# A change to a kernel

A Trainium2 kernel in Tile for eight cores. Each change is traced through the code before it is run; then its result is given, and at the end why.

## The inputs

From the reference program:

~~~python
kernel_name = 'mk_adaln_d1_jaxref_r8_e7a46e'
~~~

The reference program's inputs, by name, type and shape, before any split over the cores:

~~~text
L0_attn_x: bfloat16 [4, 512, 256]
L0_attn_wq: bfloat16 [2048, 256]
L0_attn_wk: bfloat16 [2048, 256]
L0_attn_wv: bfloat16 [2048, 256]
L0_attn_wo: bfloat16 [256, 2048]
L0_attn_q_norm_w: bfloat16 [128]
L0_attn_k_norm_w: bfloat16 [128]
L0_attn_rope_cos: bfloat16 [256, 64]
L0_attn_rope_sin: bfloat16 [256, 64]
L0_ffn_gate_weight: bfloat16 [64, 256]
L0_ffn_Wg: bfloat16 [64, 176, 256]
L0_ffn_Wu: bfloat16 [64, 176, 256]
L0_ffn_Wd: bfloat16 [64, 256, 176]
L0_ffn_Sg: bfloat16 [352, 256]
L0_ffn_Su: bfloat16 [352, 256]
L0_ffn_Sd: bfloat16 [256, 352]
L0_c: bfloat16 [4, 256]
L0_wmod: bfloat16 [256, 1536]
~~~

## The kernel

This version passes the check below. Parts that the changes do not touch are left out, as marked.

~~~python
from contextlib import ExitStack
import numpy as np
import concourse.bass as bass
from concourse import mybir
from concourse.replica_groups import get_cc_xor_peer_info
BF = mybir.dt.bfloat16
F = mybir.dt.float32
H = mybir.dt.float16
R = mybir.dt.float32r
U32 = mybir.dt.uint32
I32 = mybir.dt.int32
ALU = mybir.AluOpType
AF = mybir.ActivationFunctionType
AX = mybir.AxisListType
PSUM = bass.MemoryType.PSUM
DRAM = bass.MemoryType.DRAM
GROUPS = [list(range(8))]
C3 = ("core_a", "core_b", "hbm")
C2 = ("core_a", "core_b")
def input_shard_spec():
    return {
        "L0_attn_x": (C2, None, None),
        "L0_attn_wq": ("hbm", None),
        "L0_attn_wk": ("hbm", None),
        "L0_attn_wv": ("hbm", None),
        "L0_attn_wo": (None, "hbm"),
        "L0_ffn_Wg": (C3, None, None),
        "L0_ffn_Wu": (C3, None, None),
        "L0_ffn_Wd": (C3, None, None),
        "L0_c": (C2, None),
    }
def _tables():
    q = np.arange(768)
    c, e = q % 96, q // 96
    je = np.arange(128)
    ee, jj = je % 8, je // 8
    t = {}
    match = ee[:, None] == e[None, :]
    t["crow"] = np.where(match, c[None, :], -1)
    t["match8"] = (ee[:, None] == np.arange(8)[None, :]) * 1.0
    t["c95"] = np.where(t["match8"] > 0, 95.0, -1.0)
    t["lexcl"] = ((ee[:, None] == ee[None, :]) & (jj[:, None] < jj[None, :])) * 1.0
    selo = np.zeros((128, 6, 128))
    for x in q[c == 95]:
        m, p = divmod(x, 128)
        selo[p, m, ee == e[x]] = 1
    t["selo"] = selo
    t["mask16"] = (jj[:, None] == np.arange(16)[None, :]) * 1.0
    f = {}
    f["is95"] = (c.reshape(6, 128).T == 95) * 4096.0
    f["mb"] = (je[:, None] >= 80) * 1.0
    f["ms"] = (je[:, None] >= 32) * 1.0
    eq = e.reshape(6, 128).T
    et = np.zeros((128, 6, 120))
    for m in range(6):
        et[np.arange(128), m, 56 + eq[:, m]] = 1
    rows = np.concatenate([np.arange(2048), c])[None]
# ... lines 58 to 63 left out
def kernel(tc, ins, outs):
    nc = tc.nc
    V, A, G, T, S = nc.vector, nc.scalar, nc.gpsimd, nc.tensor, nc.sync
    I = {k.replace("L0_attn_", "").replace("L0_ffn_", "").replace("L0_", ""): v[:] for k, v in ins.items()}
# ... lines 68 to 78 left out
    with ExitStack() as top:
        P = top.enter_context(tc.sbuf_pool(name="P", bufs=1))
        DR = top.enter_context(tc.tile_pool(name="DR", bufs=1, space=DRAM))
        def sb(shape, dt, name):
            return P.tile(shape, dt, name=name)
        PX = top.enter_context(tc.sbuf_pool(name="PX", bufs=2))
        att = ExitStack()
        W = att.enter_context(tc.sbuf_pool(name="W", bufs=1))
        x_sb = W.tile([128, 4, 256], BF, name="x_sb")
        x_r = x_d.rearrange("(j p) d -> p j d", p=128)
        S.dma_start(out=x_sb[:], in_=x_r)
# ... lines 90 to 93 left out
        def load_T(w):
            wT[w] = W.tile([128, 2, 1024], BF, name=w + "T")
            S.dma_start_transpose(wT[w][:], I[w])
# ... lines 97 to 99 left out
        S.dma_start(out=wmod[:, :, 0:512], in_=wm_d[:, :, 0:512])
        load_T("wq")
        cs = sb([8, 2, 64], BF, "cs")
        S.dma_start(out=cs[:, 0, :], in_=I["rope_cos"][bass.ds(half * 8, 8), :])
        S.dma_start(out=cs[:, 1, :], in_=I["rope_sin"][bass.ds(half * 8, 8), :])
        qk = sb([8, 2, 128], BF, "qk")
        S.dma_start(out=qk[:, 0, :], in_=I["q_norm_w"].unsqueeze(0).broadcast_to([8, 128]))
        S.dma_start(out=qk[:, 1, :], in_=I["k_norm_w"].unsqueeze(0).broadcast_to([8, 128]))
        load_T("wv")
        woT = W.tile([128, 8, 256], BF, name="woT")
        S.dma_start_transpose(woT[:], I["wo"])
        S.dma_start(out=wmod[:, :, 512:1536], in_=wm_d[:, :, 512:1536])
        x_own = sb([128, 2, 256], BF, "x_own")
        S.dma_start(out=x_own[:], in_=x_d[bass.ds(half * 256, 256), :].rearrange("(j p) d -> p j d", p=128))
        gaten = sb([64, 256], BF, "gaten")
        S.dma_start(out=gaten[:], in_=I["gate_weight"])
# ... lines 116 to 129 left out
        S.dma_start(out=hc[:], in_=hcat[:])
        hv, o = {}, 0
# ... lines 132 to 135 left out
        S.dma_start(out=fc[:], in_=fcat[:])
        fv, o = {}, 0
# ... lines 138 to 141 left out
        S.dma_start(out=rowc[:], in_=rows_d[:].broadcast_to([128, 2816]))
        iot, cthr = rowc[:, 0:2048], rowc[:, 2048:2816]
        esel = sb([128, 6, 64], H, "esel")
        S.dma_start(out=esel[:], in_=etc_d[:, :, bass.ds(56 - pid * 8, 64)])
        idf = sb([128, 128], F, "idf")
# ... lines 147 to 150 left out
        idh = sb([128, 128], H, "idh")
# ... lines 152 to 158 left out
        jnk = sb([128, 1], F, "jnk")
        onesm = sb([128, 128], H, "onesm")
        G.memset(onesm[:], 1.0)
        c128 = sb([128, 2], H, "c128")
        G.memset(c128[:], 128.0)
        mean_ = sb([128, 128], F, "mean_")
        G.memset(mean_[:], 1.0 / 256)
        selk = sb([32, 16], R, "selk")
        V.tensor_tensor(selk[:], idf[0:32, 0:16], idf[0:32, 16:32], op=ALU.add)
        ones2 = sb([128, 2], H, "ones2")
        V.tensor_copy(ones2[:], onesm[:, 0:2])
        cT = sb([128, 2], F, "cT")
        scf = sb([128, 2], F, "scf")
        sc = sb([128, 2], H, "sc")
        modc = sb([128, 12], F, "modc")
# ... lines 174 to 176 left out
        ga = sb([128, 256], F, "ga")
        sbr, cbr = sb([128, 256], H, "sbr"), sb([128, 256], H, "cbr")
        gTc = sb([128, 2, 64], F, "gTc")
        crow64 = sb([128, 64], F, "crow64")
        gcol = sb([128, 8], F, "gcol")
        part = sb([128, 4, 256], H, "part")
        def gsign(E, out, in_, tmp):
            E.tensor_scalar(tmp, in_, 0.0, 2.0, op0=ALU.is_ge, op1=ALU.mult)
            E.tensor_scalar(tmp, tmp, 1.0, None, op0=ALU.subtract)
            E.tensor_tensor(out, in_, tmp, op=ALU.mult)
            E.tensor_scalar(out, out, 0.25, None, op0=ALU.max)
            E.tensor_tensor(out, out, tmp, op=ALU.mult)
        with att as st:
            W2 = st.enter_context(tc.sbuf_pool(name="W2", bufs=2))
            pA = st.enter_context(tc.tile_pool(name="pA", bufs=1, space=PSUM))
            pB = st.enter_context(tc.tile_pool(name="pB", bufs=2, space=PSUM))
            pC = st.enter_context(tc.tile_pool(name="pC", bufs=3, space=PSUM))
            pD = st.enter_context(tc.tile_pool(name="pD", bufs=2, space=PSUM))
            ET = mybir.EngineType
            st.enter_context(tc.manual_schedule(engines={ET.PE, ET.Activation, ET.DVE, ET.Pool}))
            st1 = W.tile([128, 4, 6], F, name="st1")
            mv1 = W.tile([128, 4, 2], F, name="mv1")
            rs1 = W.tile([128, 4], F, name="rs1")
            xn = W.tile([128, 4, 256], F, name="xn")
            wR = {w: W.tile([128, 2, 1024], R, name=w + "R") for w in ("wk", "wq")}
            hT = W.tile([128, 2, 512], R, name="hT")
            hT16 = W.tile([128, 2, 512], H, name="hT16")
            wjunk = W.tile([128, 512], BF, name="wjunk")
# ... lines 205 to 219 left out
            pj = pB.tile([128, 512], F, name="pj", tag="b")
            for _ in range(11):
                T.matmul(pj[:], lhsT=wjunk[:, 0:128], rhs=wjunk[:], start=True, stop=True)
            pts = [pC.tile([128, 512], F, name="pt", tag="c") for _ in range(2)]
            for j in range(4):
# ... lines 225 to 227 left out
                if j == 1:
                    pm = pD.tile([128, 4], F, name="pm", tag="a")
# ... lines 230 to 237 left out
            vt = W.tile([128, 4, 8, 130], H, name="vt")
            V.memset(vt[:, :, :, 128:130], 1.0)
            oT = W.tile([128, 8, 512], H, name="oT")
            epsb = W.tile([128, 1], F, name="epsb")
            V.memset(epsb[:], 1e-6)
            def proj(p, w, h):
                for k in range(2):
                    T.matmul(p, lhsT=wR[w][:, k, h * 128 : h * 128 + 128], rhs=hT[:, k, :], start=k == 0, stop=k == 1)
            def kproj(h):
                pk[h] = pC.tile([128, 512], F, name="pk", tag="c")
                proj(pk[h][:], "wk", h)
                sqk[h] = W2.tile([128, 512], H, name="sqk", tag="sqk", bufs=3)
                A.activation(sqk[h][:], pk[h][:], AF.Square)
            def knorm(h):
                ssb[h] = pD.tile([128, 512], F, name="ssb", tag="a")
                T.matmul(ssb[h][:], lhsT=onesm[:], rhs=sqk[h][:], start=True, stop=True)
                rb = W2.tile([128, 512], F, name="rb", tag="rb", bufs=3)
                A.activation(rb[:], ssb[h][:], AF.Abs_reciprocal_sqrt, bias=epsb[:], scale=1.0 / 128)
                kT[h] = W2.tile([128, 512], R, name="kT", tag="kT", bufs=8)
                V.scalar_tensor_tensor(kT[h][:], pk[h][:], gcol[:, h : h + 1], rb[:], op0=ALU.mult, op1=ALU.mult)
            def qproj(h, ev):
                pq = pB.tile([128, 512], F, name="pq", tag="b")
                proj(pq[:], "wq", h)
                qT[h] = W2.tile([128, 512], R, name="qT", tag="qT", bufs=4)
                (A.copy if ev is A else V.tensor_copy)(qT[h][:], pq[:])
                sqq[h] = PX.tile([128, 512], H, name="sqq", tag="sqq")
                G.tensor_tensor(sqq[h][:], qT[h][:].bitcast(F), qT[h][:].bitcast(F), op=ALU.mult)
            def qnorm(h):
                pss = pA.tile([128, 4], F, name="pss", tag="s")
                for i in range(4):
                    T.matmul(pss[:, i : i + 1], lhsT=sqq[h][:, i * 128 : i * 128 + 128], rhs=onesm[:, 0:1], start=True, stop=True)
                rq[h] = W.tile([128, 4], F, name=f"rq{h}")
                V.tensor_scalar(rq[h][:], pss[:], 1.0 / 128, 1e-6, op0=ALU.mult, op1=ALU.add)
                G.tensor_tensor(rq[h][:], rq[h][:], mh[:, 0:4], op=ALU.pow)
            def gcols():
                csq = W.tile([8, 2, 64], F, name="csq")
                V.tensor_tensor(csq[:], cs[:], cs[:], op=ALU.mult)
                cs2 = W.tile([8, 64], F, name="cs2")
                V.tensor_tensor(cs2[:], csq[:, 0, :], csq[:, 1, :], op=ALU.add)
                qkw = W.tile([8, 128], F, name="qkw")
# ... lines 278 to 282 left out
                pg = pD.tile([128, 8], F, name="pg", tag="a")
                T.transpose(pg[:], qkw[:], idf[0:8, 0:8])
                V.tensor_copy(gcol[:], pg[:])
            def vproj(j, n, ev):
                pp = pB.tile([128, 512], F, name="pp", tag="b")
                for k in range(2):
                    T.matmul(pp[:], lhsT=hT16[:, k, j * 128 : j * 128 + 128], rhs=wT["wv"][:, k, n * 512 : n * 512 + 512], start=k == 0, stop=k == 1)
                (A.copy if ev is A else V.tensor_copy)(vt[:, j, n * 4 : n * 4 + 4, 0:128], pp[:].rearrange("p (h d) -> p h d", d=128))
            pws = []
            def wo_(hs, ts=range(4)):
                for i in ts:
                    for h in hs:
                        T.matmul(pws[i][:], lhsT=oT[:, h, i * 128 : i * 128 + 128], rhs=woT[:, h, :], start=h == 0, stop=h == 7)
            blk = lambda i: i * (i + 1) // 2 * 128
            att_ = {}
            def scores(h):
                tnh = W2.tile([128, 1280], F, name="tnh", tag="tnh", bufs=3)
                att_[h] = {"tnh": tnh}
                p3 = pC.tile([128, 512], F, name="psc", tag="c")
                p2 = pC.tile([128, 512], F, name="psc", tag="c")
                p1 = pC.tile([128, 512], F, name="psc", tag="c")
                att_[h]["psc"] = ((3, p3[:]), (2, p2[:, 0:384]), (1, p1[:, 0:256]), (0, p2[:, 384:512]))
                for i, dst in att_[h]["psc"]:
                    n = (i + 1) * 128
                    T.matmul(dst, lhsT=qT[h][:, i * 128 : i * 128 + 128], rhs=kT[h][:, 0:n], start=True, stop=True)
            def tanhs(h):
                tnh = att_[h]["tnh"]
                for i, dst in att_[h]["psc"]:
                    n = (i + 1) * 128
                    A.activation(tnh[:, blk(i) : blk(i) + n], dst, AF.Tanh, scale=rq[h][:, i : i + 1])
            def masks(h):
                tnh = att_[h]["tnh"]
                B = lambda i, j: tnh[:, blk(i) + j * 128 : blk(i) + j * 128 + 128]
                for i in (3, 2, 1, 0):
                    dg = B(i, i)
                    G.affine_select(dg, dg, pattern=[[-1, 128]], compare_op=ALU.is_ge, fill=-1e4, base=0, channel_multiplier=1)
            def maxes(h):
                mx = W2.tile([128, 4], F, name="mx", tag="mx")
                nmx = W2.tile([128, 4], F, name="nmx", tag="nmx")
                att_[h]["nmx"] = nmx
                for i in (3, 2, 1, 0):
                    V.tensor_reduce(mx[:, i : i + 1], att_[h]["tnh"][:, blk(i) : blk(i + 1)], axis=AX.X, op=ALU.max)
                V.tensor_scalar(nmx[:], mx[:], -50.0, None, op0=ALU.mult)
            def exps(h):
                pr_ = W2.tile([128, 1280], H, name="pr_", tag="pr_")
                att_[h]["pr"] = pr_
                for i in (3, 2, 1, 0):
                    n = (i + 1) * 128
                    A.activation(pr_[:, blk(i) : blk(i) + n], att_[h]["tnh"][:, blk(i) : blk(i) + n], AF.Exp, scale=50.0, bias=att_[h]["nmx"][:, i : i + 1])
            SP_ = ((1, (3, 10)), (0, (0, 3)))
            def ptrans(h):
                pT = W2.tile([128, 1280], H, name="pT", tag="pT")
                att_[h]["pT"] = pT
                for u, (a, b) in SP_:
                    ptp = pD.tile([128, 1024], H, name="ptp", tag="a")
                    for n in range(a, b):
                        T.transpose(ptp[:, (n - a) * 128 : (n - a) * 128 + 128], att_[h]["pr"][:, n * 128 : n * 128 + 128], idh[:])
                    (A.copy if h == 7 and u == 0 else V.tensor_copy)(pT[:, a * 128 : b * 128], ptp[:, 0 : (b - a) * 128])
            def av(h, mm=True, ev=True):
                if mm:
                    av_mm(h)
                if ev:
                    av_ev(h)
            def av_mm(h):
                att_[h]["po"] = {}
                pT = att_[h]["pT"]
                for u, _ in SP_:
                    po = pB.tile([128, 2, 130], F, name="po", tag="b")
                    att_[h]["po"][u] = po
                    for i in (2 * u, 2 * u + 1):
                        for j in range(i + 1):
                            T.matmul(po[:, i % 2, :], lhsT=pT[:, blk(i) + j * 128 : blk(i) + j * 128 + 128], rhs=vt[:, j, h, :], start=j == 0, stop=j == i)
            def av_ev(h):
                on = W2.tile([128, 4, 128], H, name="on", tag="on")
                rinv = W2.tile([128, 4], F, name="rinv", tag="rinv")
                att_[h]["on"] = on
                for u, _ in SP_:
                    po = att_[h]["po"][u]
                    V.reciprocal(rinv[:, 2 * u : 2 * u + 2], po[:, :, 128])
                    V.tensor_tensor(on[:, 2 * u : 2 * u + 2, :], po[:, :, 0:128], rinv[:, 2 * u : 2 * u + 2].unsqueeze(2).broadcast_to([128, 2, 128]), op=ALU.mult)
            def otrans(h, ev):
                pot = pD.tile([128, 512], H, name="pot", tag="a")
                for i in range(4):
                    T.transpose(pot[:, i * 128 : i * 128 + 128], att_[h]["on"][:, i, :], idh[:])
                (A.copy if ev is A else V.tensor_copy)(oT[:, h, :], pot[:])
            scb = W.tile([128, 2, 128], H, name="scb")
            gatef = W.tile([64, 256], F, name="gatef")
            gTr = W.tile([128, 2, 64], F, name="gTr")
            gTs = W.tile([128, 2, 64], F, name="gTs")
            def mods_cols():
                pm2 = pB.tile([128, 8], F, name="pm2", tag="b")
                for i in range(4, 12):
                    for k in range(2):
                        T.matmul(pm2[:, i - 4 : i - 3], lhsT=wmod[:, k, i * 128 : i * 128 + 128], rhs=sc[:, k : k + 1], start=k == 0, stop=k == 1)
                V.tensor_copy(modc[:, 4:12], pm2[:])
            def mods_row(i, dst):
                pmr = pB.tile([128, 256], F, name="pmr", tag="b")
                for k in range(2):
                    T.matmul(pmr[:], lhsT=scb[:, k, :], rhs=wmod[:, k, i * 256 : i * 256 + 256], start=k == 0, stop=k == 1)
                V.tensor_scalar(dst[:], pmr[:], 1.0 if i == 4 else 0.0, None, op0=ALU.add)
            def gates():
                pgt = pB.tile([128, 2, 64], F, name="pgt", tag="b")
                for k in range(2):
                    T.transpose(pgt[:, k, :], gatef[:, k * 128 : k * 128 + 128], idf[0:64, 0:64])
                V.tensor_copy(gTr[:], pgt[:])
            def signs():
                G.tensor_scalar(modc[:, 8:10], modc[:, 8:10], 1.0, None, op0=ALU.add)
                for k in range(2):
                    G.tensor_scalar(gTs[:, k, :], gTr[:, k, :], modc[:, 8 + k : 9 + k], None, op0=ALU.mult)
                gsign(G, gac[:], modc[:, 4:6], gtc[:])
                gsign(G, gbc[:], modc[:, 10:12], gtc[:])
            def gates2():
                pga = pB.tile([128, 256], F, name="pga", tag="b")
                for k in range(2):
                    T.matmul(pga[:, k * 128 : k * 128 + 128], lhsT=gac[:, k : k + 1].broadcast_to([128, 128]), rhs=idf[:], start=True, stop=True)
                V.tensor_copy(ga[:], pga[:])
                pmn = pB.tile([128, 2, 64], F, name="pmn", tag="b")
                for k in range(2):
                    T.matmul(pmn[:, 0, :], lhsT=mean_[:], rhs=gTs[:, k, :], start=k == 0, stop=k == 1)
                for k in range(2):
                    T.matmul(pmn[:, 1, :], lhsT=modc[:, 6 + k : 7 + k].broadcast_to([128, 128]), rhs=gTr[:, k, :], start=k == 0, stop=k == 1)
                V.tensor_tensor(gTc[:], gTs[:], pmn[:, 0:1, :].broadcast_to([128, 2, 64]), op=ALU.subtract)
                V.tensor_copy(crow64[:], pmn[:, 1, :])
            for k in range(2):
                G.tensor_copy(hT16[:, k, :], hT[:, k, :].bitcast(F))
            G.tensor_copy(scb[:], sc[:].unsqueeze(2).broadcast_to([128, 2, 128]))
            gcols()
            kproj(0)
# ... lines 411 to 435 left out
            def open_wo():
                pws.extend(p_.tile([128, 256], F, name="pw_", tag=t_) for p_, t_ in ((pC, "c"), (pC, "c"), (pC, "c"), (pA, "s")))
# ... lines 438 to 468 left out
            open_wo()
            wo_(range(5))
            exps(6)
            maxes(7)
            av_ev(5)
            otrans(5, V)
            ptrans(6)
            gates2()
            av(6)
            exps(7)
            wo_([5])
            otrans(6, V)
            ptrans(7)
            wo_([6])
            pos = []
            on = W2.tile([128, 4, 128], H, name="on", tag="on")
            rinv = W2.tile([128, 4], F, name="rinv", tag="rinv")
            pT = att_[7]["pT"]
            for u in (1, 0):
                po = pB.tile([128, 2, 130], F, name="po", tag="b")
                pos.append(po)
                for i in (2 * u, 2 * u + 1):
                    for j in range(i + 1):
                        T.matmul(po[:, i % 2, :], lhsT=pT[:, blk(i) + j * 128 : blk(i) + j * 128 + 128], rhs=vt[:, j, 7, :], start=j == 0, stop=j == i)
                V.reciprocal(rinv[:, 2 * u : 2 * u + 2], po[:, :, 128])
                V.tensor_scalar(on[:, 2 * u, :], po[:, 0, 0:128], rinv[:, 2 * u : 2 * u + 1], None, op0=ALU.mult)
                A.activation(on[:, 2 * u + 1, :], po[:, 1, 0:128], AF.Copy, scale=rinv[:, 2 * u + 1 : 2 * u + 2])
            A.activation(jnk[:], eps5[:], AF.Abs_reciprocal_sqrt)
            for u in (1, 0):
                pot = pD.tile([128, 256], H, name="pot", tag="a")
                for i in range(2):
                    T.transpose(pot[:, i * 128 : i * 128 + 128], on[:, 2 * u + i, :], idh[:])
                V.tensor_copy(oT[:, 7, u * 256 : u * 256 + 256], pot[:])
                for i in (2 * u, 2 * u + 1):
                    wo_([7], (i,))
                for i in (2 * u, 2 * u + 1):
                    V.tensor_tensor(part[:, i, :], pws[i][:], ga[:], op=ALU.mult)
        recv = PX.tile([128, 512], H, name="recv", tag="sqq")[:].rearrange("p (j d) -> p j d", j=2)
        with tc.collective(replica_groups=GROUPS, shared_outs=[recv], sems=1, stream="pair") as cc:
            for arm in tc.SwitchCoreId(engines=[mybir.EngineType.Pool], n=128):
                r = arm.logical % 8
                peer = get_cc_xor_peer_info(arm.logical, 1)
# ... lines 511 to 517 left out
        Z = top.enter_context(tc.sbuf_pool(name="Z", bufs=1))
        x1T = Z.tile([128, 2, 256], F, name="x1T")
        h2w = Z.tile([128, 2, 320], H, name="h2w")
        wenc = Z.tile([128, 8, 2, 8], F, name="wenc")
        w8 = Z.tile([128, 16, 8], F, name="w8")
        hbuf = DR.tile([2048, 320], H, name="hbuf")
        h2T = Z.tile([128, 2, 256], H, name="h2T")
        sact = Z.tile([128, 3, 256], H, name="sact")
        with ExitStack() as st:
            X = st.enter_context(tc.sbuf_pool(name="X", bufs=1))
            pA = st.enter_context(tc.tile_pool(name="qA", bufs=3, space=PSUM))
            pB = st.enter_context(tc.tile_pool(name="qB", bufs=3, space=PSUM))
            ET = mybir.EngineType
            with tc.manual_schedule(engines={ET.PE, ET.Activation, ET.DVE}):
                xp = X.tile([128, 2, 256], F, name="xp")
                V.tensor_tensor(xp[:], x_own[:], part[:, bass.ds(vhalf * 2, 2), :], op=ALU.add)
                px = [pA.tile([128, 256], F, name="px", tag="a") for _ in range(2)]
                for k in range(2):
# ... lines 536 to 544 left out
                x1 = X.tile([128, 2, 256], F, name="x1")
                st2 = X.tile([128, 2, 6], F, name="st2")
                mv2 = X.tile([128, 2, 2], F, name="mv2")
# ... lines 548 to 553 left out
                rs2 = X.tile([128, 2], F, name="rs2")
                A.activation(rs2[:], mv2[:, :, 1], AF.Abs_reciprocal_sqrt, bias=eps5[:])
                A.activation(jnk[:], eps5[:], AF.Exp)
                plg = pB.tile([128, 2, 64], F, name="plg", tag="b")
# ... lines 558 to 560 left out
                lg = X.tile([128, 2, 64], F, name="lg")
                for j in range(2):
                    V.scalar_tensor_tensor(lg[:, j, :], plg[:, j, :], rs2[:, j : j + 1], crow64[:], op0=ALU.mult, op1=ALU.add)
                gm = X.tile([128, 2, 8], F, name="gm")
                t8 = X.tile([128, 2, 8], F, name="t8")
                u8 = X.tile([128, 2, 8], F, name="u8")
                nmx = X.tile([128, 2], F, name="nmx2")
                sel = X.tile([128, 2, 64], F, name="sel")
                ex = X.tile([128, 2, 64], F, name="ex")
                sm = X.tile([128, 2], F, name="sm")
                nb = X.tile([128, 2], F, name="nb")
                xn2 = X.tile([128, 2, 256], H, name="xn2")
                lm = X.tile([128, 2, 64], F, name="lm")
# ... lines 574 to 601 left out
            with tc.collective(replica_groups=GROUPS, shared_outs=[w8[:], hbuf[:]], sems=2) as cc:
# ... lines 603 to 607 left out
                )
                cc.wait_inc(cc.sems[0], 16, acquire=[w8[:]])
                cc.wait_inc(cc.sems[1], 16, acquire=[hbuf[:]])
            ph = pB.tile([128, 2, 256], H, name="ph", tag="b")
            for k in range(2):
# ... lines 613 to 615 left out
            for m, o_ in ((0, 0), (1, 128), (2, 224)):
                pgu = pB.tile([128, 2, 256], F, name="pgu", tag="b")
# ... lines 618 to 620 left out
                sl = X.tile([128, 256], H, name="sl", tag="sl", bufs=2)
                A.activation(sl[:], pgu[:, 0, :], AF.Silu)
                if m == 2:
                    V.scalar_tensor_tensor(sact[:, m, :], sl[:], fv["ms"], pgu[:, 1, :], op0=ALU.mult, op1=ALU.mult)
                else:
                    V.tensor_tensor(sact[:, m, :], sl[:], pgu[:, 1, :], op=ALU.mult)
        ysb = [Z.tile([128, 8, 256], H, name=f"ysb{k}") for k in range(2)]
        with ExitStack() as st:
            Y = st.enter_context(tc.sbuf_pool(name="Y", bufs=1))
            pA = st.enter_context(tc.tile_pool(name="rA", bufs=4, space=PSUM))
            pB = st.enter_context(tc.tile_pool(name="rB", bufs=4, space=PSUM))
            pw8 = pA.tile([128, 128], F, name="pw8", tag="a")
            T.transpose(pw8[:], w8[:].rearrange("p j e -> p (j e)"), idf[:])
            mT = Y.tile([128, 128], H, name="mT")
            V.tensor_scalar(mT[:], pw8[:], 0.0, None, op0=ALU.is_gt)
            cum = Y.tile([128, 128], H, name="cum")
            V.tensor_tensor_scan(cum[:], onesm[:], mT[:], 0.0, ALU.mult, ALU.add)
            tot = cum[:, 127:128]
            pof = pA.tile([128, 12], F, name="pof", tag="a")
            T.matmul(pof[:, 0:1], lhsT=hv["lexcl"], rhs=tot, start=True, stop=True)
            T.matmul(pof[:, 2:10], lhsT=tot.broadcast_to([128, 128]), rhs=hv["match8"], start=True, stop=True)
            of = Y.tile([128, 10], F, name="of")
            V.tensor_copy(of[:, 0:1], pof[:, 0:1])
            V.tensor_copy(of[:, 2:10], pof[:, 2:10])
            oin = Y.tile([128, 1], F, name="oin")
            V.tensor_tensor(oin[:], of[:, 0:1], tot, op=ALU.add)
            t95 = Y.tile([128, 8], F, name="t95")
            V.tensor_tensor(t95[:], hv["match8"], of[:, 2:10], op=ALU.mult)
            V.scalar_tensor_tensor(hv["crow"].rearrange("p (e c) -> p e c", c=96)[:, :, 95], t95[:], -1.0, hv["c95"], op0=ALU.add, op1=ALU.max)
            V.tensor_scalar(cthr.rearrange("p (e c) -> p e c", c=96)[:, :, 95], of[:, 2:10], 1.0, 95.0, op0=ALU.subtract, op1=ALU.max)
            gpos = Y.tile([128, 128], H, name="gpos")
            gneg = Y.tile([128, 128], H, name="gneg")
            V.tensor_scalar(gpos[:], cum[:], of[:, 0:1], None, op0=ALU.add)
            V.tensor_scalar(gneg[:], gpos[:], -1.0, None, op0=ALU.mult)
            aex = Y.tile([128, 768], H, name="aex")
            ain = Y.tile([128, 768], H, name="ain")
            V.tensor_scalar(aex[:], hv["crow"], of[:, 0:1], None, op0=ALU.is_ge)
            V.tensor_scalar(ain[:], hv["crow"], oin[:, 0:1], None, op0=ALU.is_ge)
            le = Y.tile([128, 768], H, name="le")
            ptk = pA.tile([128, 6], F, name="ptk", tag="a")
            for u in range(2):
                us = slice(u * 384, u * 384 + 384)
                pM = pB.tile([128, 384], F, name="pM", tag="b")
                T.matmul(pM[:], lhsT=gpos[:], rhs=aex[:, us], start=True, stop=False)
                T.matmul(pM[:], lhsT=gneg[:], rhs=ain[:, us], start=False, stop=True)
                V.tensor_tensor(le[:, us], pM[:], cthr[:, us], op=ALU.is_le)
                for m in range(3 * u, 3 * u + 3):
                    T.matmul(ptk[:, m : m + 1], lhsT=ain[:, m * 128 : m * 128 + 128], rhs=c128[:, 0:1], start=True, stop=False)
                    T.matmul(ptk[:, m : m + 1], lhsT=le[:, m * 128 : m * 128 + 128], rhs=onesm[:, 0:1], start=False, stop=True)
            idx = Y.tile([128, 6], U32, name="idx")
            V.tensor_scalar(idx[:], ptk[:], 2047.0, None, op0=ALU.min)
            tokc = Y.tile([128, 6], F, name="tokc")
            V.tensor_tensor(tokc[:], ptk[:], fv["is95"], op=ALU.add)
            rows = Y.tile([128, 6, 320], H, name="rows")
            for m in range(6):
                G.indirect_dma_start(rows[:, m, :], None, hbuf[:], bass.IndirectOffsetOnAxis(ap=idx[:, m : m + 1], axis=0))
            comb = Y.tile([128, 6, 2048], H, name="comb")
            for m in range(6):
                V.tensor_scalar(comb[:, m, :], iot, tokc[:, m : m + 1], None, op0=ALU.is_equal)
            wov = Y.tile([128, 128], H, name="wov")
            V.tensor_scalar(wov[:], pw8[:], 1.0, None, op0=ALU.subtract)
            ovm = Y.tile([128, 128], H, name="ovm")
            V.tensor_scalar(ovm[:], gpos[:], 96.0, None, op0=ALU.is_ge)
            V.tensor_tensor(ovm[:], ovm[:], mT[:], op=ALU.mult)
            V.tensor_tensor(wov[:], wov[:], ovm[:], op=ALU.mult)
            wox = Y.tile([128, 16, 128], H, name="wox")
            V.tensor_tensor(wox[:], wov[:].unsqueeze(1).broadcast_to([128, 16, 128]), hv["mask16"].unsqueeze(2).broadcast_to([128, 16, 128]), op=ALU.mult)
            bufT = Y.tile([128, 2, 768], H, name="bufT")
            wsl = Y.tile([128, 6, 64], F, name="wsl")
            wq_ = Y.tile([128, 6], F, name="wq_")
            ap = [Y.tile([128, 2, 3, 2, 128], H, name=f"ap{g}") for g in range(2)]
            for g in range(2):
                G.memset(ap[g][:], 0.0)
            osb = Y.tile([128, 6, 256], H, name="osb")
            for g in range(2):
                for k in range(2):
                    p_ = pA.tile([128, 384], H, name="pbt", tag="a")
                    for mm in range(3):
                        T.transpose(p_[:, mm * 128 : mm * 128 + 128], rows[:, g * 3 + mm, k * 128 : k * 128 + 128], idh[:])
                    (A.copy if k else V.tensor_copy)(bufT[:, k, g * 384 : g * 384 + 384], p_[:])
                ms = slice(3 * g, 3 * g + 3)
                V.tensor_tensor(wsl[:, ms, :], rows[:, ms, 256:320], esel[:, ms, :], op=ALU.mult)
                V.tensor_reduce(wq_[:, ms], wsl[:, ms, :], axis=AX.X, op=ALU.add)
                V.scalar_tensor_tensor(wq_[:, ms], fv["is95"][:, ms], 1.0 / 4096, wq_[:, ms], op0=ALU.mult, op1=ALU.max)
                for kc in range(2):
                    pz = []
                    for wt in (wgT, wuT):
                        p0 = pB.tile([128, 384], F, name="p0", tag="b")
# ... lines 709 to 716 left out
                    sl = Y.tile([128, 384], H, name="sl2", tag="sl2", bufs=2)
# ... lines 718 to 728 left out
                for mm in range(3):
                    po = pA.tile([128, 256], F, name="pout", tag="a")
                    for n, (kc, q) in enumerate(((0, 0), (0, 1), (1, 0), (1, 1))):
                        T.matmul(po[:], lhsT=ap[g][:, kc, mm, q, :], rhs=wdT[:, kc, (g * 4 + mm + q) * 256 : (g * 4 + mm + q) * 256 + 256], start=n == 0, stop=n == 3)
                    m = g * 3 + mm
                    A.activation(osb[:, m, :], po[:], AF.Copy, scale=wq_[:, m : m + 1])
            po95 = pA.tile([128, 256], F, name="po95", tag="a")
            for m in range(6):
                T.matmul(po95[:], lhsT=hv["selo"][:, m * 128 : m * 128 + 128], rhs=osb[:, m, :], start=m == 0, stop=m == 5)
            r95 = Y.tile([128, 256], H, name="r95")
            V.tensor_copy(r95[:], po95[:])
            woxf = wox[:].rearrange("p j t -> p (j t)")
            for k in range(2):
                for n in range(4):
                    py = pB.tile([128, 512], F, name="py", tag="b")
                    for m in range(6):
                        T.matmul(py[:], lhsT=osb[:, m, k * 128 : k * 128 + 128], rhs=comb[:, m, n * 512 : n * 512 + 512], start=m == 0, stop=False)
                    T.matmul(py[:], lhsT=r95[:, k * 128 : k * 128 + 128], rhs=woxf[:, n * 512 : n * 512 + 512], start=False, stop=True)
                    (A.copy if n % 2 else V.tensor_copy)(ysb[k][:, 2 * n : 2 * n + 2, :].rearrange("p s t -> p (s t)"), py[:])
        yr = [Z.tile([128, 8, 256], H, name=f"yr{k}") for k in range(2)]
        finT = Z.tile([128, 2, 256], BF, name="finT")
        fin = Z.tile([128, 2, 2, 128], BF, name="fin")
        fall = [Z.tile([128, 8, 256], BF, name=f"fall{j}") for j in range(2)]
        with tc.tile_pool(name="sA", bufs=2, space=PSUM) as pA:
# ... lines 753 to 757 left out
            pfT = pA.tile([128, 2, 2, 128], BF, name="pfT", tag="t")
            for k in range(2):
                pf = pA.tile([128, 256], F, name="pf", tag="f")
# ... lines 761 to 778 left out
~~~

## The check

Each version is built for the chip and then run in the instruction-level simulator with its race detector on. The run must end, and the outputs must be finite and agree with the reference within bounds. A version can fail by a data race, a semaphore race, a deadlock, NaN or inf, wrong values, a read of memory that it has not written, or a refusal by the build. The simulator fills memory that was never written with NaN and refuses most reads of bytes that still belong to an earlier tile. Tile gives a tile its slot at its first write; tiles of one tag take their slots in the order in which the code first writes them, while other ready work may be reordered; a deadlock over slots is found when the kernel is built.

## Change 1, to the kernel above

~~~diff
--- before.py
+++ after.py
@@ -40,12 +40,6 @@
     t["match8"] = (ee[:, None] == np.arange(8)[None, :]) * 1.0
     t["c95"] = np.where(t["match8"] > 0, 95.0, -1.0)
     t["lexcl"] = ((ee[:, None] == ee[None, :]) & (jj[:, None] < jj[None, :])) * 1.0
-    selo = np.zeros((128, 6, 128))
-    for x in q[c == 95]:
-        m, p = divmod(x, 128)
-        selo[p, m, ee == e[x]] = 1
-    t["selo"] = selo
-    t["mask16"] = (jj[:, None] == np.arange(16)[None, :]) * 1.0
     f = {}
     f["is95"] = (c.reshape(6, 128).T == 95) * 4096.0
     f["mb"] = (je[:, None] >= 80) * 1.0
@@ -160,7 +154,7 @@
         onesm = sb([128, 128], H, "onesm")
         G.memset(onesm[:], 1.0)
         c128 = sb([128, 2], H, "c128")
-        G.memset(c128[:], 128.0)
+        G.memset(c128[:], -128.0)
         mean_ = sb([128, 128], F, "mean_")
         G.memset(mean_[:], 1.0 / 256)
         selk = sb([32, 16], R, "selk")
@@ -330,19 +324,20 @@
                     n = (i + 1) * 128
                     A.activation(pr_[:, blk(i) : blk(i) + n], att_[h]["tnh"][:, blk(i) : blk(i) + n], AF.Exp, scale=50.0, bias=att_[h]["nmx"][:, i : i + 1])
             SP_ = ((1, (3, 10)), (0, (0, 3)))
-            def ptrans(h):
-                pT = W2.tile([128, 1280], H, name="pT", tag="pT")
-                att_[h]["pT"] = pT
+            def ptrans(h, us=(1, 0)):
+                if us[0] == 1:
+                    att_[h]["pT"] = W2.tile([128, 1280], H, name="pT", tag="pT")
+                pT = att_[h]["pT"]
                 for u, (a, b) in SP_:
+                    if u not in us:
+                        continue
                     ptp = pD.tile([128, 1024], H, name="ptp", tag="a")
                     for n in range(a, b):
                         T.transpose(ptp[:, (n - a) * 128 : (n - a) * 128 + 128], att_[h]["pr"][:, n * 128 : n * 128 + 128], idh[:])
                     (A.copy if h == 7 and u == 0 else V.tensor_copy)(pT[:, a * 128 : b * 128], ptp[:, 0 : (b - a) * 128])
-            def av(h, mm=True, ev=True):
-                if mm:
-                    av_mm(h)
-                if ev:
-                    av_ev(h)
+            def av(h):
+                av_mm(h)
+                av_ev(h)
             def av_mm(h):
                 att_[h]["po"] = {}
                 pT = att_[h]["pT"]
@@ -352,14 +347,18 @@
                     for i in (2 * u, 2 * u + 1):
                         for j in range(i + 1):
                             T.matmul(po[:, i % 2, :], lhsT=pT[:, blk(i) + j * 128 : blk(i) + j * 128 + 128], rhs=vt[:, j, h, :], start=j == 0, stop=j == i)
-            def av_ev(h):
+            def av_ev(h, split=False):
                 on = W2.tile([128, 4, 128], H, name="on", tag="on")
                 rinv = W2.tile([128, 4], F, name="rinv", tag="rinv")
                 att_[h]["on"] = on
                 for u, _ in SP_:
                     po = att_[h]["po"][u]
                     V.reciprocal(rinv[:, 2 * u : 2 * u + 2], po[:, :, 128])
-                    V.tensor_tensor(on[:, 2 * u : 2 * u + 2, :], po[:, :, 0:128], rinv[:, 2 * u : 2 * u + 2].unsqueeze(2).broadcast_to([128, 2, 128]), op=ALU.mult)
+                    if split:
+                        V.tensor_scalar(on[:, 2 * u, :], po[:, 0, 0:128], rinv[:, 2 * u : 2 * u + 1], None, op0=ALU.mult)
+                        A.activation(on[:, 2 * u + 1, :], po[:, 1, 0:128], AF.Copy, scale=rinv[:, 2 * u + 1 : 2 * u + 2])
+                    else:
+                        V.tensor_tensor(on[:, 2 * u : 2 * u + 2, :], po[:, :, 0:128], rinv[:, 2 * u : 2 * u + 2].unsqueeze(2).broadcast_to([128, 2, 128]), op=ALU.mult)
             def otrans(h, ev):
                 pot = pD.tile([128, 512], H, name="pot", tag="a")
                 for i in range(4):
@@ -391,18 +390,18 @@
                     G.tensor_scalar(gTs[:, k, :], gTr[:, k, :], modc[:, 8 + k : 9 + k], None, op0=ALU.mult)
                 gsign(G, gac[:], modc[:, 4:6], gtc[:])
                 gsign(G, gbc[:], modc[:, 10:12], gtc[:])
+            pg2 = []
             def gates2():
-                pga = pB.tile([128, 256], F, name="pga", tag="b")
+                pga = pB.tile([128, 384], F, name="pga", tag="b")
+                pg2.append(pga)
                 for k in range(2):
                     T.matmul(pga[:, k * 128 : k * 128 + 128], lhsT=gac[:, k : k + 1].broadcast_to([128, 128]), rhs=idf[:], start=True, stop=True)
-                V.tensor_copy(ga[:], pga[:])
-                pmn = pB.tile([128, 2, 64], F, name="pmn", tag="b")
-                for k in range(2):
-                    T.matmul(pmn[:, 0, :], lhsT=mean_[:], rhs=gTs[:, k, :], start=k == 0, stop=k == 1)
-                for k in range(2):
-                    T.matmul(pmn[:, 1, :], lhsT=modc[:, 6 + k : 7 + k].broadcast_to([128, 128]), rhs=gTr[:, k, :], start=k == 0, stop=k == 1)
-                V.tensor_tensor(gTc[:], gTs[:], pmn[:, 0:1, :].broadcast_to([128, 2, 64]), op=ALU.subtract)
-                V.tensor_copy(crow64[:], pmn[:, 1, :])
+                A.copy(ga[:], pga[:, 0:256])
+                for k in range(2):
+                    T.matmul(pga[:, 256:320], lhsT=mean_[:], rhs=gTs[:, k, :], start=k == 0, stop=k == 1)
+                for k in range(2):
+                    T.matmul(pga[:, 320:384], lhsT=modc[:, 6 + k : 7 + k].broadcast_to([128, 128]), rhs=gTr[:, k, :], start=k == 0, stop=k == 1)
+                A.copy(crow64[:], pga[:, 320:384])
             for k in range(2):
                 G.tensor_copy(hT16[:, k, :], hT[:, k, :].bitcast(F))
             G.tensor_copy(scb[:], sc[:].unsqueeze(2).broadcast_to([128, 2, 128]))
@@ -473,36 +472,28 @@
             av_ev(5)
             otrans(5, V)
             ptrans(6)
+            exps(7)
+            ptrans(7, (1,))
+            av_mm(6)
+            ptrans(7, (0,))
+            wo_([5])
+            av_ev(6, True)
+            av_mm(7)
+            otrans(6, A)
             gates2()
-            av(6)
-            exps(7)
-            wo_([5])
-            otrans(6, V)
-            ptrans(7)
+            av_ev(7, True)
             wo_([6])
-            pos = []
-            on = W2.tile([128, 4, 128], H, name="on", tag="on")
-            rinv = W2.tile([128, 4], F, name="rinv", tag="rinv")
-            pT = att_[7]["pT"]
-            for u in (1, 0):
-                po = pB.tile([128, 2, 130], F, name="po", tag="b")
-                pos.append(po)
-                for i in (2 * u, 2 * u + 1):
-                    for j in range(i + 1):
-                        T.matmul(po[:, i % 2, :], lhsT=pT[:, blk(i) + j * 128 : blk(i) + j * 128 + 128], rhs=vt[:, j, 7, :], start=j == 0, stop=j == i)
-                V.reciprocal(rinv[:, 2 * u : 2 * u + 2], po[:, :, 128])
-                V.tensor_scalar(on[:, 2 * u, :], po[:, 0, 0:128], rinv[:, 2 * u : 2 * u + 1], None, op0=ALU.mult)
-                A.activation(on[:, 2 * u + 1, :], po[:, 1, 0:128], AF.Copy, scale=rinv[:, 2 * u + 1 : 2 * u + 2])
             A.activation(jnk[:], eps5[:], AF.Abs_reciprocal_sqrt)
             for u in (1, 0):
                 pot = pD.tile([128, 256], H, name="pot", tag="a")
                 for i in range(2):
-                    T.transpose(pot[:, i * 128 : i * 128 + 128], on[:, 2 * u + i, :], idh[:])
+                    T.transpose(pot[:, i * 128 : i * 128 + 128], att_[7]["on"][:, 2 * u + i, :], idh[:])
                 V.tensor_copy(oT[:, 7, u * 256 : u * 256 + 256], pot[:])
                 for i in (2 * u, 2 * u + 1):
                     wo_([7], (i,))
                 for i in (2 * u, 2 * u + 1):
                     V.tensor_tensor(part[:, i, :], pws[i][:], ga[:], op=ALU.mult)
+            V.tensor_tensor(gTc[:], gTs[:], pg2[0][:, 256:320].unsqueeze(1).broadcast_to([128, 2, 64]), op=ALU.subtract)
         recv = PX.tile([128, 512], H, name="recv", tag="sqq")[:].rearrange("p (j d) -> p j d", j=2)
         with tc.collective(replica_groups=GROUPS, shared_outs=[recv], sems=1, stream="pair") as cc:
             for arm in tc.SwitchCoreId(engines=[mybir.EngineType.Pool], n=128):
@@ -523,6 +514,9 @@
         hbuf = DR.tile([2048, 320], H, name="hbuf")
         h2T = Z.tile([128, 2, 256], H, name="h2T")
         sact = Z.tile([128, 3, 256], H, name="sact")
+        ap = [Z.tile([128, 2, 3, 2, 128], H, name=f"ap{g}") for g in range(2)]
+        for g in range(2):
+            G.memset(ap[g][:], 0.0)
         with ExitStack() as st:
             X = st.enter_context(tc.sbuf_pool(name="X", bufs=1))
             pA = st.enter_context(tc.tile_pool(name="qA", bufs=3, space=PSUM))
@@ -629,68 +623,68 @@
             Y = st.enter_context(tc.sbuf_pool(name="Y", bufs=1))
             pA = st.enter_context(tc.tile_pool(name="rA", bufs=4, space=PSUM))
             pB = st.enter_context(tc.tile_pool(name="rB", bufs=4, space=PSUM))
-            pw8 = pA.tile([128, 128], F, name="pw8", tag="a")
-            T.transpose(pw8[:], w8[:].rearrange("p j e -> p (j e)"), idf[:])
-            mT = Y.tile([128, 128], H, name="mT")
-            V.tensor_scalar(mT[:], pw8[:], 0.0, None, op0=ALU.is_gt)
-            cum = Y.tile([128, 128], H, name="cum")
-            V.tensor_tensor_scan(cum[:], onesm[:], mT[:], 0.0, ALU.mult, ALU.add)
-            tot = cum[:, 127:128]
-            pof = pA.tile([128, 12], F, name="pof", tag="a")
-            T.matmul(pof[:, 0:1], lhsT=hv["lexcl"], rhs=tot, start=True, stop=True)
-            T.matmul(pof[:, 2:10], lhsT=tot.broadcast_to([128, 128]), rhs=hv["match8"], start=True, stop=True)
-            of = Y.tile([128, 10], F, name="of")
-            V.tensor_copy(of[:, 0:1], pof[:, 0:1])
-            V.tensor_copy(of[:, 2:10], pof[:, 2:10])
-            oin = Y.tile([128, 1], F, name="oin")
-            V.tensor_tensor(oin[:], of[:, 0:1], tot, op=ALU.add)
-            t95 = Y.tile([128, 8], F, name="t95")
-            V.tensor_tensor(t95[:], hv["match8"], of[:, 2:10], op=ALU.mult)
-            V.scalar_tensor_tensor(hv["crow"].rearrange("p (e c) -> p e c", c=96)[:, :, 95], t95[:], -1.0, hv["c95"], op0=ALU.add, op1=ALU.max)
-            V.tensor_scalar(cthr.rearrange("p (e c) -> p e c", c=96)[:, :, 95], of[:, 2:10], 1.0, 95.0, op0=ALU.subtract, op1=ALU.max)
-            gpos = Y.tile([128, 128], H, name="gpos")
-            gneg = Y.tile([128, 128], H, name="gneg")
-            V.tensor_scalar(gpos[:], cum[:], of[:, 0:1], None, op0=ALU.add)
-            V.tensor_scalar(gneg[:], gpos[:], -1.0, None, op0=ALU.mult)
-            aex = Y.tile([128, 768], H, name="aex")
-            ain = Y.tile([128, 768], H, name="ain")
-            V.tensor_scalar(aex[:], hv["crow"], of[:, 0:1], None, op0=ALU.is_ge)
-            V.tensor_scalar(ain[:], hv["crow"], oin[:, 0:1], None, op0=ALU.is_ge)
-            le = Y.tile([128, 768], H, name="le")
-            ptk = pA.tile([128, 6], F, name="ptk", tag="a")
-            for u in range(2):
-                us = slice(u * 384, u * 384 + 384)
-                pM = pB.tile([128, 384], F, name="pM", tag="b")
-                T.matmul(pM[:], lhsT=gpos[:], rhs=aex[:, us], start=True, stop=False)
-                T.matmul(pM[:], lhsT=gneg[:], rhs=ain[:, us], start=False, stop=True)
-                V.tensor_tensor(le[:, us], pM[:], cthr[:, us], op=ALU.is_le)
-                for m in range(3 * u, 3 * u + 3):
-                    T.matmul(ptk[:, m : m + 1], lhsT=ain[:, m * 128 : m * 128 + 128], rhs=c128[:, 0:1], start=True, stop=False)
-                    T.matmul(ptk[:, m : m + 1], lhsT=le[:, m * 128 : m * 128 + 128], rhs=onesm[:, 0:1], start=False, stop=True)
-            idx = Y.tile([128, 6], U32, name="idx")
-            V.tensor_scalar(idx[:], ptk[:], 2047.0, None, op0=ALU.min)
-            tokc = Y.tile([128, 6], F, name="tokc")
-            V.tensor_tensor(tokc[:], ptk[:], fv["is95"], op=ALU.add)
             rows = Y.tile([128, 6, 320], H, name="rows")
-            for m in range(6):
-                G.indirect_dma_start(rows[:, m, :], None, hbuf[:], bass.IndirectOffsetOnAxis(ap=idx[:, m : m + 1], axis=0))
             comb = Y.tile([128, 6, 2048], H, name="comb")
-            for m in range(6):
-                V.tensor_scalar(comb[:, m, :], iot, tokc[:, m : m + 1], None, op0=ALU.is_equal)
-            wov = Y.tile([128, 128], H, name="wov")
-            V.tensor_scalar(wov[:], pw8[:], 1.0, None, op0=ALU.subtract)
-            ovm = Y.tile([128, 128], H, name="ovm")
-            V.tensor_scalar(ovm[:], gpos[:], 96.0, None, op0=ALU.is_ge)
-            V.tensor_tensor(ovm[:], ovm[:], mT[:], op=ALU.mult)
-            V.tensor_tensor(wov[:], wov[:], ovm[:], op=ALU.mult)
-            wox = Y.tile([128, 16, 128], H, name="wox")
-            V.tensor_tensor(wox[:], wov[:].unsqueeze(1).broadcast_to([128, 16, 128]), hv["mask16"].unsqueeze(2).broadcast_to([128, 16, 128]), op=ALU.mult)
+            with tc.manual_schedule(engines={ET.PE, ET.DVE, ET.Pool}):
+                pw8 = pA.tile([128, 128], F, name="pw8", tag="a")
+                T.transpose(pw8[:], w8[:].rearrange("p j e -> p (j e)"), idf[:])
+                mT = Y.tile([128, 128], H, name="mT")
+                V.tensor_scalar(mT[:], pw8[:], 0.0, None, op0=ALU.is_gt)
+                cum = Y.tile([128, 128], H, name="cum")
+                V.tensor_tensor_scan(cum[:], onesm[:], mT[:], 0.0, ALU.mult, ALU.add)
+                tot = cum[:, 127:128]
+                pof = pA.tile([128, 12], F, name="pof", tag="a")
+                T.matmul(pof[:, 0:1], lhsT=hv["lexcl"], rhs=tot, start=True, stop=True)
+                T.matmul(pof[:, 2:10], lhsT=tot.broadcast_to([128, 128]), rhs=hv["match8"], start=True, stop=True)
+                oin = Y.tile([128, 1], F, name="oin")
+                V.tensor_tensor(oin[:], pof[:, 0:1], tot, op=ALU.add)
+                gpos = Y.tile([128, 128], H, name="gpos")
+                V.tensor_scalar(gpos[:], cum[:], pof[:, 0:1], None, op0=ALU.add)
+                t95 = Y.tile([128, 8], F, name="t95")
+                V.tensor_tensor(t95[:], hv["match8"], pof[:, 2:10], op=ALU.mult)
+                V.tensor_scalar(cthr.rearrange("p (e c) -> p e c", c=96)[:, :, 95], pof[:, 2:10], 1.0, 95.0, op0=ALU.subtract, op1=ALU.max)
+                V.scalar_tensor_tensor(hv["crow"].rearrange("p (e c) -> p e c", c=96)[:, :, 95], t95[:], -1.0, hv["c95"], op0=ALU.add, op1=ALU.max)
+                aex = Y.tile([128, 768], H, name="aex")
+                ain = Y.tile([128, 768], H, name="ain")
+                le = Y.tile([128, 768], H, name="le")
+                ptk = [pA.tile([128, 3], F, name="ptk", tag="a") for _ in range(2)]
+                idx = Y.tile([128, 6], U32, name="idx")
+                tokc = Y.tile([128, 6], F, name="tokc")
+                pM = []
+                for u in range(2):
+                    us = slice(u * 384, u * 384 + 384)
+                    V.tensor_scalar(aex[:, us], hv["crow"][:, us], pof[:, 0:1], None, op0=ALU.is_ge)
+                    V.tensor_scalar(ain[:, us], hv["crow"][:, us], oin[:, 0:1], -1.0, op0=ALU.is_ge, op1=ALU.mult)
+                    pM.append(pB.tile([128, 384], F, name="pM", tag="b"))
+                    T.matmul(pM[u][:], lhsT=gpos[:], rhs=aex[:, us], start=True, stop=False)
+                    T.matmul(pM[u][:], lhsT=gpos[:], rhs=ain[:, us], start=False, stop=True)
+                for u in range(2):
+                    us = slice(u * 384, u * 384 + 384)
+                    V.tensor_tensor(le[:, us], pM[u][:], cthr[:, us], op=ALU.is_le)
+                    for mm in range(3):
+                        ms = slice((3 * u + mm) * 128, (3 * u + mm) * 128 + 128)
+                        T.matmul(ptk[u][:, mm : mm + 1], lhsT=ain[:, ms], rhs=c128[:, 0:1], start=True, stop=False)
+                        T.matmul(ptk[u][:, mm : mm + 1], lhsT=le[:, ms], rhs=onesm[:, 0:1], start=False, stop=True)
+                for u in range(2):
+                    V.tensor_scalar(idx[:, 3 * u : 3 * u + 3], ptk[u][:], 2047.0, None, op0=ALU.min)
+                for m in range(6):
+                    G.indirect_dma_start(rows[:, m, :], None, hbuf[:], bass.IndirectOffsetOnAxis(ap=idx[:, m : m + 1], axis=0))
+                for u in range(2):
+                    V.tensor_tensor(tokc[:, 3 * u : 3 * u + 3], ptk[u][:], fv["is95"][:, 3 * u : 3 * u + 3], op=ALU.add)
+                wov = Y.tile([128, 128], H, name="wov")
+                V.tensor_scalar(wov[:], pw8[:], 1.0, None, op0=ALU.subtract)
+                ovm = Y.tile([128, 128], H, name="ovm")
+                V.tensor_scalar(ovm[:], gpos[:], 96.0, None, op0=ALU.is_ge)
+                V.tensor_tensor(ovm[:], ovm[:], mT[:], op=ALU.mult)
+                V.tensor_tensor(wov[:], wov[:], ovm[:], op=ALU.mult)
+                for m in range(6):
+                    V.tensor_scalar(comb[:, m, :], iot, tokc[:, m : m + 1], None, op0=ALU.is_equal)
+            for e in range(8):
+                m, p = divmod(96 * e + 95, 128)
+                S.dma_start(out=comb[p : p + 1, m, :].rearrange("p (j t) -> p j t", t=128), in_=wov[e:128:8, :])
             bufT = Y.tile([128, 2, 768], H, name="bufT")
             wsl = Y.tile([128, 6, 64], F, name="wsl")
             wq_ = Y.tile([128, 6], F, name="wq_")
-            ap = [Y.tile([128, 2, 3, 2, 128], H, name=f"ap{g}") for g in range(2)]
-            for g in range(2):
-                G.memset(ap[g][:], 0.0)
             osb = Y.tile([128, 6, 256], H, name="osb")
             for g in range(2):
                 for k in range(2):
@@ -732,18 +726,11 @@
                         T.matmul(po[:], lhsT=ap[g][:, kc, mm, q, :], rhs=wdT[:, kc, (g * 4 + mm + q) * 256 : (g * 4 + mm + q) * 256 + 256], start=n == 0, stop=n == 3)
                     m = g * 3 + mm
                     A.activation(osb[:, m, :], po[:], AF.Copy, scale=wq_[:, m : m + 1])
-            po95 = pA.tile([128, 256], F, name="po95", tag="a")
-            for m in range(6):
-                T.matmul(po95[:], lhsT=hv["selo"][:, m * 128 : m * 128 + 128], rhs=osb[:, m, :], start=m == 0, stop=m == 5)
-            r95 = Y.tile([128, 256], H, name="r95")
-            V.tensor_copy(r95[:], po95[:])
-            woxf = wox[:].rearrange("p j t -> p (j t)")
             for k in range(2):
                 for n in range(4):
                     py = pB.tile([128, 512], F, name="py", tag="b")
                     for m in range(6):
-                        T.matmul(py[:], lhsT=osb[:, m, k * 128 : k * 128 + 128], rhs=comb[:, m, n * 512 : n * 512 + 512], start=m == 0, stop=False)
-                    T.matmul(py[:], lhsT=r95[:, k * 128 : k * 128 + 128], rhs=woxf[:, n * 512 : n * 512 + 512], start=False, stop=True)
+                        T.matmul(py[:], lhsT=osb[:, m, k * 128 : k * 128 + 128], rhs=comb[:, m, n * 512 : n * 512 + 512], start=m == 0, stop=m == 5)
                     (A.copy if n % 2 else V.tensor_copy)(ysb[k][:, 2 * n : 2 * n + 2, :].rearrange("p s t -> p (s t)"), py[:])
         yr = [Z.tile([128, 8, 256], H, name=f"yr{k}") for k in range(2)]
         finT = Z.tile([128, 2, 256], BF, name="finT")
~~~

### Trace

1. Hunks in order.
 - `_tables` drops `selo` and `mask16`.
 - `c128` becomes -128.
 - `ptrans` takes `us`; `av` loses its flags; `av_ev` gains `split`, which moves half of the `po` read to ACT.
 - `gates2` merges `pga` and `pmn` into one `pga` [128,384] of pB tag "b", evacuates through ACT and leaves `gTc` for later.
 - The tail of the attention is reordered around `exps(7)`, `av_mm(6)`, `av_mm(7)`, `gates2()` and `av_ev(7, True)`, touching pB, pD and W2 tags.
 - `ap` moves to pool Z with an early memset.
 - The routing block goes under `manual_schedule`, drops `of`, `gneg` and `wox`, splits `ptk` in two, makes `ain` negative, and adds eight DMAs into `comb`.
 - The `po95`/`r95` path goes, and the `py` groups close at m == 5.

2. Tables. `hv["selo"]` and `hv["mask16"]` have no reader left in the printed lines: their matmul and multiply are removed. The unpacking of `hcat` into `hv` is left out, as is part of `_tables`, so whether it names the dropped keys cannot be read here.

3. Signs. `ain` is now `is_ge` times -1, so 0 or -1. `ptk` adds `ain` times `c128[:, 0:1]`, (-1)(-128) = 128 per hit, as the old 1 × 128. `pM` adds `gpos`·`aex` and `gpos`·`ain`, which equals the old `gpos`·`aex` + `gneg`·`ain`. Both agree with the former arithmetic.

4. Overflow rows. Row q = 96e+95 goes to (m, p) = divmod(q, 128): e=0 gives (0, 95), e=3 gives (2+1, 383-384 < 0), so recomputed: 96·3+95 = 383 gives (2, 127), and e=7 gives 767, (5, 127). These are the places where `selo` had its ones. `tokc` there is at least 4096, so `is_equal` against `iot` leaves a zero row. The DMA then writes `wov[e:128:8, :]`, 16 partitions by 128, over 2048 elements: element (j, t) of `wov` row 8j+e lands at 128j+t, which is what `wov` times `mask16` selected. `ovm` and `wov` are unchanged in formula. `wq_` is at least 1 on these rows in both versions, so the product matches. The DMA source steps partitions in dim 0 alone, and the destination has one partition with later steps inside its row, as the Trainium skill's DMA page requires. The [1,16,128] against [16,128] shapes hold equal element counts; acceptance of that shape pair is builder behaviour not shown.

5. Routing PSUM. rA has 4 slots: `pw8`, `pof`, `ptk[0]`, `ptk[1]` take all four. The next tag "a" tile is `pbt`, after `wov` has read `pw8`. DVE's `wov` needs nothing that follows it. rB gets two `pM` of 4. No cycle arises here. `ap` in Z is memset before the later writes of it.

6. PSUM in the attention tail. Banks: pA 1, pB 2, pC 3, pD 2, eight in all, so pB has exactly two slots for tag "b". Can each new tile of tag "b" find one? The order of first writes in the new tail is:
 - `av_mm(6)`: po6(u=1), po6(u=0);
 - `av_mm(7)`: po7(u=1), po7(u=0);
 - `gates2()`: pga.

 `av_mm(6)` takes the slots after po5 is read by `av_ev(5)`, which precedes it. po7(1) needs po6(1) released. Its readers in `av_ev(6, True)` are the DVE reciprocal, the DVE `tensor_scalar` and the ACT `A.activation(on[:, 2 * u + 1, :], po[:, 1, 0:128], AF.Copy, ...)`. All are issued before `av_mm(7)`, and need only `av_mm(6)`. So both po7 tiles get slots.

7. `pga` is the fifth. Its slot must come from po7(1) or po7(0). A release depends on all accessors of the tile. Readers of po7 are in `av_ev(7, True)` only, written after `gates2()`. Could those readers still run while PE waits for `pga`? On DVE, `gates2` now contains no DVE instruction, so DVE proceeds to `V.reciprocal` and `V.tensor_scalar` of `av_ev(7)`. On ACT, the order is `otrans(6, A)` copy, `A.copy(ga[:], pga[:, 0:256])`, `A.copy(crow64[:], pga[:, 320:384])`, then the `A.activation` that reads `po[:, 1, 0:128]` of po7(1), and then that of po7(0).

8. Whether ACT may run that activation early: the block is under `st.enter_context(tc.manual_schedule(engines={ET.PE, ET.Activation, ET.DVE, ET.Pool}))`, which by its name and the hand-interleaved code holds these four engines to code order. The PSUM page of the Trainium skill also says the ScalarE queue is strict FIFO, so an issued `A.copy` that waits blocks what is behind it.

9. The cycle, then:
 - PE's first `pga` matmul waits for the release of po7(1);
 - that release waits for ACT's scaled copy of `po[:, 1, 0:128]` for h = 7, u = 1;
 - that copy sits behind `A.copy(ga[:], pga[:, 0:256])` on ACT;
 - and that copy waits for the `pga` matmuls on PE.

 Taking the other slot, po7(0), does not help: its ACT reader sits further back still. No other pB tile is free, since po6 gave its slots to po7.

10. Test against the old order. There `gates2` stood before `av(6)`, with `pga` and `pmn` taking slots of po5, already read by `av_ev(5)`, and its evacuations were on DVE before any reader of a later po. So the old order had no such loop. The swap of `gates2()` below `av_mm(7)` and above `av_ev(7, True)` is what makes it.

11. Remaining tags. pD: ptp6 (two), ptp7(1), ptp7(0), pot6, then two pots, each evacuated by an instruction issued before the next but one needs it. `pr_`, `pT` and `on` have 2 slots: head 7 takes those of head 5, whose readers (`ptrans(5)`, `av_mm(5)`, `otrans(5, V)`) come earlier. `pga` is read last by `gTc`, with no pB tile after it. In `pga`, groups run one after another, and a start clears bits, not data, so earlier columns survive.

12. Weighing. Values, rows and banks elsewhere trace through; the unseen `hv` unpacking and the DMA shape pair stay open. The slot cycle in step 9 is certain if ACT keeps code order, and slot cycles are found when the kernel is built, ahead of any value. The forecast is a deadlock over pB tag "b" between `pga` and the two po tiles of head 7. The residual chance rests on ACT being allowed to be reordered.

Verdict before the run: it deadlocks (chance of passing: 7 in 100).

### Result

The version deadlocked.

~~~text
concourse.bass_interp.DeadlockException: Deadlock detected!
Tile pga_1206 (needed by I-1207, InstMatmult from kernel.py::398) is waiting for a slot of tag 'b' of pool 'pB' (bufs=2); all of that tag's slots are held by po_1188, po_1196.
If the tiles on a line above must be live at the same time, raise bufs= for their tag or give some of them another tag.
Core 0, ins I-1208, InstMatmult from kernel.py::398 deadlocked waiting for instruction I-1207, InstMatmult from kernel.py::398 to start in instruction I-1208
Core 0, ins I-1209, InstTensorCopy from kernel.py::399 deadlocked waiting for instruction I-1207, InstMatmult from kernel.py::398 to complete in instruction I-1209
Core 0, ins I-1209, InstTensorCopy from kernel.py::399 deadlocked waiting for instruction I-1208, InstMatmult from kernel.py::398 to complete in instruction I-1209
Core 0, ins I-1210, InstMatmult from kernel.py::401 deadlocked waiting for instruction I-1209, InstTensorCopy from kernel.py::399 to complete in instruction I-1210
Core 0, ins I-1210, InstMatmult from kernel.py::401 deadlocked waiting for instruction I-1207, InstMatmult from kernel.py::398 to start in instruction I-1210
Core 0, ins I-1210, InstMatmult from kernel.py::401 deadlocked waiting for instruction I-1208, InstMatmult from kernel.py::398 to start in instruction I-1210
Core 0, ins I-1211, InstMatmult from kernel.py::401 deadlocked waiting for instruction I-1209, InstTensorCopy from kernel.py::399 to complete in instruction I-1211
Core 0, ins I-1211, InstMatmult from kernel.py::401 deadlocked waiting for instruction I-1210, InstMatmult from kernel.py::401 to start in instruction I-1211
Core 0, ins I-1211, InstMatmult from kernel.py::401 deadlocked waiting for instruction I-1208, InstMatmu
~~~

## Trying a fix

Step 9 found this fault: `pga_1206`, wanted by matmul I-1207, waits for a slot of tag 'b' of `pB` (bufs=2), held by `po_1188` and `po_1196`, head 7's tiles. A repair must put their ACT readers ahead of `gates2()`'s ACT copies; exchanging the two calls does so.

~~~diff
--- before.py
+++ after.py
@@ -481,6 +481,6 @@
             av_mm(7)
             otrans(6, A)
+            av_ev(7, True)
             gates2()
-            av_ev(7, True)
             wo_([6])
             A.activation(jnk[:], eps5[:], AF.Abs_reciprocal_sqrt)
~~~

All readers of head 7's `po` tiles now precede `gates2()` and need only `av_mm(7)`, so `pga` gets a slot. It keeps that slot until `gTc`, and no later tile of tag "b" follows. `ga` is still written before `part` reads it, and the slot counts stay the same. The remaining risk is a fault that the deadlock hid, such as the eight DMAs into `comb`, the new routing schedule or the earlier `ap` memset; their arithmetic traces through. Chance of passing: 86 in 100.

The patched version passed the check.

The run confirms that the exchange cures the fault; the patched version was not run on a chip. It takes nothing from change 1 that could have worked: while head 7's tiles hold both slots, `gates2()`'s matmuls cannot start before one of those tiles is evacuated. "A repair must put their ACT readers ahead" is too strong: a free slot of another tag would serve. "need only `av_mm(7)`" is false: the `A.activation` also needs `rinv`, and `on` needs head 5's slot.

## Why change 1 failed

Two slot rules decide the case, with ACT held to code order by `manual_schedule`. The first is stated with the check: a tile takes its slot at its first write. The second is the one in step 7: a slot comes free only when all accesses of the tile in it are done. Before the change, `gates2()` stood in front of both heads' `av` matmuls in code order, so no unread `po` of a later head could hold a slot that `pga` or `pmn` needed.

On a chip. The build stops while the instructions are being ordered, so no program exists and nothing reaches a chip.

The trace in hindsight. The forecast was right. Steps 7 and 9 decided it, and they hold. The order of first writes in step 6 holds too, but its words that the readers of head 6's `po` tiles "need only `av_mm(6)`" are false: the `tensor_scalar` and the `A.activation` also need `rinv`, and `on` and `rinv` need slots that earlier heads used. Those needs are met by instructions earlier in the code, so the forecast stands.

Step 8 rested on the name `manual_schedule` for ACT's order; both results agree with it, since exchanging two calls in the code was enough to remove the deadlock.

Steps 2 and 4 left the `hv` unpacking and the DMA shape pair open. The failure did not settle the DMA shape pair. The patched version passes with both untouched, so the check accepts them.

To carry over. When a tile's first write is moved between the first writes and the last uses of other tiles of its tag, count the live tiles of that tag against `bufs`, and check whether a use that must end before a slot comes free stands, on an engine held to code order, behind an instruction that waits for the new tile.
